# A change to a kernel

A Trainium2 kernel in Tile. Each change is traced through the code before it is run; then its result is given, and at the end why.

## The inputs

From the reference program:

~~~python
kernel_name = 'mk_recurrent_d1_jaxref_r4_34a3f0'
~~~

The reference program's inputs, by name, type and shape:

~~~text
L0_attn_x: float32 [4, 2048, 256]
L0_attn_Wq: float32 [256, 256]
L0_attn_bq: float32 [256]
L0_attn_Wk: float32 [256, 256]
L0_attn_bk: float32 [256]
L0_attn_Wv: float32 [256, 256]
L0_attn_bv: float32 [256]
L0_attn_gamma: float32 [1]
L0_ffn_w_gate: float32 [704, 256]
L0_ffn_w_up: float32 [704, 256]
L0_ffn_w_down: float32 [256, 704]
~~~

## The kernel

This version passes the check below.

~~~python
from contextlib import ExitStack
import concourse.bass as bass
import concourse.tile as tile
from concourse import mybir
from concourse.masks import make_identity
from concourse._compat import with_exitstack
F32 = mybir.dt.float32
BF16 = mybir.dt.bfloat16
F16 = mybir.dt.float16
F32R = mybir.dt.float32r
AF = mybir.ActivationFunctionType
ALU = mybir.AluOpType
AX = mybir.AxisListType
LN_EPS = 1e-5
ATT_EPS = 1e-6
MIN_SCALE = 1e-12
BLK = 16
F16_EXPONENT = 0x7C00
SHORT = 1.0 - 2.0**-13
STEP = 2.0**12
DOWN = 1.0 - 3 * 2.0**-24
@with_exitstack
def kernel_body(
    ctx: ExitStack,
    tc: tile.TileContext,
    x: bass.AP,
    wq: bass.AP,
    bq: bass.AP,
    wk: bass.AP,
    bk: bass.AP,
    wv: bass.AP,
    bv: bass.AP,
    gamma: bass.AP,
    w_gate: bass.AP,
    w_up: bass.AP,
    w_down: bass.AP,
    out: bass.AP,
):
    nc = tc.nc
    B, C, L = x.shape
    FF = w_gate.shape[0]
    P = 128
    T = 2
    GT = T * P
    NG = C // GT
    N = B * NG
    KC = L // P
    NB = FF // 64
    HF = T * FF
    NIC = HF // P
    CB = P // BLK
    NS = NIC + T * L // P
    I32 = mybir.dt.int32
    U16 = mybir.dt.uint16
    ctx.enter_context(tc.manual_schedule())
    const = ctx.enter_context(tc.tile_pool(name="const", bufs=1))
    small = ctx.enter_context(tc.tile_pool(name="small", bufs=3))
    tok = ctx.enter_context(tc.tile_pool(name="tok", bufs=1))
    alg = ctx.enter_context(tc.tile_pool(name="alg", bufs=1))
    ps_tp = ctx.enter_context(tc.tile_pool(name="ps_tp", bufs=2, space=bass.MemoryType.PSUM))
    ps_gu = ctx.enter_context(tc.tile_pool(name="ps_gu", bufs=3, space=bass.MemoryType.PSUM))
    ps_od = ctx.enter_context(tc.tile_pool(name="ps_od", bufs=1, space=bass.MemoryType.PSUM))
    dram = ctx.enter_context(tc.tile_pool(name="dram", bufs=2, space=bass.MemoryType.DRAM))
    ps_at = ctx.enter_context(tc.tile_pool(name="ps_at", bufs=1, space=bass.MemoryType.PSUM))
    ps_gr = ctx.enter_context(tc.tile_pool(name="ps_gr", bufs=1, space=bass.MemoryType.PSUM))
    def group_of(t: bass.AP, n: int) -> bass.AP:
        b, g = divmod(n, NG)
        return t[b, g * GT : (g + 1) * GT, :].rearrange("(p t) d -> p t d", t=T)
    x_sb = {}
    def load_x(n: int):
        if n < N:
            xt = tok.tile([P, T, L], F32, tag="x", name=f"x_{n}", bufs=5)
            nc.sync.dma_start(xt, group_of(x, n))
            x_sb[n] = xt
    x_last = {}
    def reload_x(n: int, tag: str = "xl"):
        if 0 <= n < N:
            x_last[n] = tok.tile([P, T, L], F32, tag=tag, name=f"xl_{n}", bufs=2)
            nc.sync.dma_start(x_last[n], group_of(x, n))
    chunks = [(j0, min(4, NB - j0)) for j0 in range(0, NB, 4)]
    wgu_n = []
    load_x(0)
    for j0, nb in chunks:
        tag, bufs = ("h", 3) if len(wgu_n) < 2 else ("hqt", 1)
        w = tok.tile([P, HF], F32, tag=tag, name=f"wgu_n{j0}", bufs=bufs)
        rows = slice(j0 * 64, (j0 + nb) * 64)
        for p0, part, queue in ((0, w_gate, nc.sync if j0 else nc.scalar), (64, w_up, nc.sync)):
            queue.dma_start(
                w[p0 : p0 + 64, 0 : nb * L].rearrange("p (j k) -> p j k", k=L),
                part[rows, :].rearrange("(j p) k -> p j k", p=64),
            )
        wgu_n.append(w)
        load_x(len(wgu_n))
    wqk_n = const.tile([P, 2, KC, L], F32, tag="wqk_n", name="wqk_n")
    nc.sync.dma_start(wqk_n[:, 0], wq.rearrange("(t p) k -> p t k", p=P))
    nc.sync.dma_start(wqk_n[:, 1], wk.rearrange("(t p) k -> p t k", p=P))
    wv_sb = const.tile([P, KC, L + 2], F32, tag="wv", name="wv_sb")
    for i in range(2):
        o = i * (P + 1)
        nc.sync.dma_start(
            wv_sb[:, :, o : o + P], wv[:, i * P : (i + 1) * P].rearrange("(t p) k -> p t k", p=P)
        )
    bqk_col = const.tile([P, 2 * KC], F32, tag="bqk", name="bqk_col")
    nc.sync.dma_start(bqk_col[:, 0:KC], bq.rearrange("(c p) -> p c", p=P))
    nc.sync.dma_start(bqk_col[:, KC:], bk.rearrange("(c p) -> p c", p=P))
    nc.sync.dma_start(wv_sb[:, :, P], bv.rearrange("(c p) -> p c", p=P))
    gam = const.tile([P, 1], F32, tag="gam", name="gam")
    nc.sync.dma_start(gam, gamma.partition_broadcast(P))
    load_x(4)
    wd_n = tok.tile([P, NS * P], F32, tag="se", name="wd_n", bufs=1)[:, 0:HF]
    nc.sync.dma_start(
        wd_n.rearrange("p (t i) -> p t i", t=KC), w_down.rearrange("(t p) i -> p t i", p=P)
    )
    load_x(5)
    load_x(6)
    ident = const.tile([P, P], F32, tag="ident", name="ident")
    make_identity(nc, ident)
    nc.gpsimd.memset(wv_sb[:, :, L + 1 : L + 2], 1.0)
    xns = []
    for i in range(4):
        xn = const.tile([P, T, L + 1], F32, tag=f"xn{i}", name=f"xn{i}")
        nc.gpsimd.memset(xn[:, :, L : L + 1], 1.0)
        xns.append(xn)
    nc.scalar.activation(small.tile([P, 1], F32, tag="warm", name="warm"), ident[:, 0:1], AF.Silu)
    def largest(sc: bass.AP, src: bass.AP):
        nc.vector.tensor_reduce(
            sc, src.rearrange("p a (n k) -> p a n k", k=BLK), AX.X, ALU.max, apply_absolute_value=True
        )
    def inverse(sc: bass.AP, nm: str, turned=None) -> bass.AP:
        n = sc.shape[1]
        tag = "invw" if turned is None else "inv"
        inv = small.tile([P, NS * CB], F32, tag=tag, name=f"inv_{nm}", bufs=2)[:, 0:n]
        nc.vector.tensor_scalar(sc, sc, 1.0 / 6.0, MIN_SCALE, ALU.mult, ALU.max)
        if turned is None:
            nc.vector.reciprocal(inv, sc)
        else:
            nc.vector.reciprocal(inv.rearrange("p (g b) -> p g b", b=CB), turned)
        return inv
    def over(y: bass.AP, src: bass.AP, inv: bass.AP):
        a, n = src.shape[1], inv.shape[1]
        nc.vector.scalar_tensor_tensor(
            y.rearrange("p (a n k) -> p a n k", a=a, k=BLK),
            src.rearrange("p a (n k) -> p a n k", k=BLK),
            DOWN,
            inv.rearrange("p (a n) -> p a n", a=a).unsqueeze(3).to_broadcast([P, a, n // a, BLK]),
            ALU.mult,
            ALU.mult,
        )
    def scaled(src: bass.AP, y: bass.AP, nm: str, multiplier=nc.vector):
        a = src.shape[1]
        n = y.shape[1] // BLK
        sc = small.tile([P, NIC * CB], F32, tag="sch", name=f"sc_{nm}")[:, 0:n]
        largest(sc, src)
        inv = inverse(sc, nm)
        if multiplier is nc.vector:
            over(y, src, inv)
        else:
            nc.vector.tensor_scalar(inv, inv, DOWN, None, ALU.mult)
            multiplier.tensor_tensor(
                y.rearrange("p (a n k) -> p a n k", a=a, k=BLK),
                src.rearrange("p a (n k) -> p a n k", k=BLK),
                inv.rearrange("p (a n) -> p a n", a=a).unsqueeze(3).to_broadcast([P, a, n // a, BLK]),
                ALU.mult,
            )
        return sc, y, nm
    def short(y: bass.AP, nm: str):
        return short_part(grid_tile(y, nm), y, 0, y.shape[1])
    def grid_tile(y: bass.AP, nm: str):
        return tok.tile([P, NS * P], F16, tag="t", name=f"t_{nm}", bufs=2)[:, 0 : y.shape[1]]
    def short_part(t: bass.AP, y: bass.AP, lo: int, hi: int):
        upper = y.bitcast(BF16).rearrange("p (f two) -> p f two", two=2)[:, :, 1]
        nc.scalar.activation(t[:, lo:hi], upper[:, lo:hi], AF.Copy, scale=1.0 + 2.0**-9)
        return t
    def on_grid(t: bass.AP, nm: str):
        m = tok.tile([P, NS * P], BF16, tag="m", name=f"m_{nm}")[:, 0 : t.shape[1]]
        nc.vector.tensor_scalar(m.bitcast(U16), t.bitcast(U16), F16_EXPONENT, None, ALU.bitwise_and)
        nc.vector.tensor_scalar(m, m.bitcast(F16), 1.0, 96.0, ALU.max, ALU.mult)
        q = t.bitcast(BF16)
        nc.vector.tensor_tensor(q, m, t, ALU.add)
        nc.vector.tensor_tensor(q, q, m, ALU.subtract)
        return q
    def rounded(state, t) -> bass.AP:
        sc, y, nm = state
        q = on_grid(t, nm)
        nc.vector.tensor_tensor(
            y.rearrange("p (n k) -> p n k", k=BLK),
            q.rearrange("p (n k) -> p n k", k=BLK),
            sc.unsqueeze(2).to_broadcast([P, sc.shape[1], BLK]),
            ALU.mult,
        )
        return y
    def inv_sqrt_first(v: bass.AP, nm: str):
        shape = list(v.shape)
        y = small.tile(shape, F32, tag=f"isq_y{shape}", name=f"isq_y_{nm}")
        r = small.tile(shape, F32, tag=f"isq_r{shape}", name=f"isq_r_{nm}")
        nc.vector.tensor_scalar(y.bitcast(I32), v.bitcast(I32), 1, None, ALU.logical_shift_right)
        nc.vector.tensor_scalar(
            y.bitcast(I32), y.bitcast(I32), -1.0, float(0x5F3759DF), ALU.mult, ALU.add
        )
        return y, r
    def inv_sqrt_steps(dst: bass.AP, v: bass.AP, y: bass.AP, r: bass.AP):
        for i in range(3):
            nc.gpsimd.tensor_tensor(r, y, y, ALU.mult)
            nc.gpsimd.tensor_tensor(r, r, v, ALU.mult)
            nc.gpsimd.tensor_scalar(r, r, -0.5, 1.5, ALU.mult, ALU.add)
            nc.gpsimd.tensor_tensor(y if i < 2 else dst, y, r, ALU.mult)
    stats, xnt, xqt, hs, gates = {}, {}, {}, {}, {}
    grams, whole, ready = {}, {}, {}
    def statistics(*ns: int):
        ns = [n for n in ns if n < N]
        if not ns:
            return
        K = T * len(ns)
        mv = small.tile([P, 3 * T, 2], F32, tag="mv", name=f"mv_{ns[0]}")[:, 0:K, :]
        st = small.tile([P, 3 * T, 6], F32, tag="bn", name=f"bn_{ns[0]}", bufs=2)[:, 0:K, :]
        for i, n in enumerate(ns):
            for t in range(T):
                nc.vector.bn_stats(st[:, i * T + t, :], x_sb[n][:, t, :])
        for i in range(K):
            nc.vector.bn_aggr(mv[:, i, :], st[:, i, :])
        ve = small.tile([P, 3 * T], F32, tag="ve", name=f"ve_{ns[0]}", bufs=2)[:, 0:K]
        nc.vector.tensor_scalar(ve, mv[:, :, 1], LN_EPS, None, ALU.add)
        return ns, mv, ve, inv_sqrt_first(ve, f"ln{ns[0]}")
    def deviations(state):
        if state is None:
            return
        ns, mv, ve, first = state
        K = T * len(ns)
        rstd = small.tile([P, 3 * T], F32, tag="rstd", name=f"rstd_{ns[0]}")[:, 0:K]
        shift = small.tile([P, 3 * T], F32, tag="shift", name=f"shift_{ns[0]}")[:, 0:K]
        nc.gpsimd.tensor_scalar(shift, mv[:, :, 0], -1.0, None, ALU.mult)
        inv_sqrt_steps(rstd, ve, *first)
        nc.gpsimd.tensor_tensor(shift, shift, rstd, ALU.mult)
        for i, n in enumerate(ns):
            part = slice(i * T, (i + 1) * T)
            stats[n] = rstd[:, part], shift[:, part]
    def normalize(n: int):
        if n >= N:
            return
        rstd, shift = stats.pop(n)
        for t in range(T):
            nc.scalar.activation(
                xns[n % len(xns)][:, t, 0:L],
                x_sb[n][:, t, :],
                AF.Identity,
                scale=rstd[:, t : t + 1],
                bias=shift[:, t : t + 1],
            )
    def evict(dst: bass.AP, src: bass.AP):
        nc.scalar.copy(dst, src)
    def gram_step(n: int):
        if n >= N:
            return
        b, g = divmod(n, NG)
        if g == 0:
            grams[b] = ps_gr.tile([P, 512], F32, tag="gram", name=f"gram_{b}")
        xn = xns[n % len(xns)]
        for t in range(T):
            for c, o in ((0, 0), (1, L + 1)):
                nc.tensor.matmul(
                    grams[b][:, o : o + L + 1 - c * P],
                    xn[:, t, c * P : (c + 1) * P],
                    xn[:, t, c * P : L + 1],
                    start=(g == 0 and t == 0 and c == 0),
                    stop=(g == NG - 1 and t == T - 1),
                    skip_group_check=True,
                )
    def turn_xn(n: int):
        if n >= N:
            return
        xn = xns[n % len(xns)]
        tp = ps_tp.tile([P, 512], F32, tag="tp", name=f"tp_xn{n}")
        for c in range(KC):
            for t in range(T):
                o = c * GT + t * P
                nc.tensor.transpose(tp[:, o : o + P], xn[:, t, c * P : (c + 1) * P], ident)
        xt = tok.tile([P, KC, GT], F32, tag="xnt", name=f"xnt_{n}", bufs=10)
        evict(xt.rearrange("p c t -> p (c t)"), tp)
        xnt[n] = xt
    def tokens(n: int) -> bass.AP:
        return xns[n % len(xns)][:, :, 0:L]
    def scale_x(n: int):
        y = tok.tile([P, T * L], F32, tag="f", name=f"y_x{n}", bufs=2)
        return scaled(tokens(n), y, f"x{n}")
    HELD = 4
    def turn_xq(n: int, xq: bass.AP):
        tp = ps_tp.tile([P, 512], F32, tag="tp", name=f"tp_xq{n}")
        for o in range(0, T * L, P):
            nc.tensor.transpose(tp[:, o : o + P], xq[:, o : o + P], ident)
        xqt[n] = tok.tile([P, T, KC, P], F32, tag=f"xq{n % 3}", name=f"xqt_{n}", bufs=2)
        evict(xqt[n].rearrange("p t c k -> p (t c k)"), tp)
    scales, spread_sc, turned = {}, {}, {}
    def scale_h(n: int, m: int = N):
        ng = NS if m < N else NIC
        scales[n] = small.tile([P, NS * CB], F32, tag="scs", name=f"scs_{n}", bufs=2)[:, 0 : ng * CB]
        sc = scales[n].rearrange("p (b g) -> p g b", b=CB)
        src = hs.pop(n).rearrange("p (t f) -> p t f", t=T)
        largest(sc[:, 0:NIC, :], src)
        if m < N:
            largest(sc[:, NIC:, :], tokens(m))
        inv = inverse(scales[n], f"h{n}", sc)
        y = tok.tile([P, NS * P], F32, tag="y", name=f"y_h{n}", bufs=1)[:, 0 : ng * P]
        over(y[:, 0:HF], src, inv[:, 0 : NIC * CB])
        if m < N:
            over(y[:, HF:], tokens(m), inv[:, NIC * CB :])
        return y
    def turn_scales(key, tag: str = "se"):
        sc = scales.pop(key)
        n = sc.shape[1]
        tp = ps_tp.tile([P, 512], F32, tag="tp", name=f"tp_sc{key}")
        nc.tensor.transpose(tp[0:n, 0:P], sc, ident)
        st = small.tile([P, P], F32, tag="sct", name=f"sct_{key}", bufs=2)
        evict(st[0:n, :], tp[0:n, 0:P])
        there = dram.tile([NS * CB, P], F32, tag="there", name=f"there_{key}")
        nc.sync.dma_start(there[0:n, :], st[0:n, :])
        most = NS * P if tag == "se" else HF
        se = tok.tile([P, most], F32, tag=tag, name=f"se_{key}", bufs=1 if tag == "se" else 3)[:, 0 : n * BLK]
        nc.sync.dma_start(
            se,
            there[0:n, :]
            .rearrange("(b g) t -> b (g t)", b=CB)
            .unsqueeze(1)
            .to_broadcast([CB, BLK, n * BLK]),
        )
        spread_sc[key] = se
    def turn_q(n: int, q: bass.AP, tag: str = "qt"):
        F = q.shape[1]
        most = NS if tag == "qt" else NIC
        qt = tok.tile([P, most, P], BF16, tag=tag, name=f"qt_{n}", bufs=1 if tag == "qt" else 3)
        nc.sync.dma_start_transpose(qt[:, 0 : F // P, :], q)
        turned[n] = qt.rearrange("p g t -> p (g t)")
    def rescale_x(n: int, key: int):
        f = tok.tile([P, T * L], F32, tag="f", name=f"f_{n}", bufs=2)
        nc.gpsimd.tensor_tensor(f, turned[key][:, HF:], spread_sc[key][:, HF:], ALU.mult)
        return f
    def part(n: int, i: int):
        return tok.tile([P, T * L], F32R, tag=f"xq{i}", name=f"xq{i}_{n}", bufs=2)
    def part_a(n: int, f: bass.AP):
        a = part(n, 0)
        nc.scalar.activation(a, f, AF.Copy, scale=SHORT)
        xqt[n] = [a]
    def part_b(n: int, f: bass.AP):
        b = part(n, 1)
        nc.gpsimd.tensor_tensor(b, f, xqt[n][0].bitcast(F32), ALU.subtract)
        xqt[n].append(b)
    def part_m(n: int):
        a, b = xqt[n]
        m = part(n, 2)
        nc.vector.scalar_tensor_tensor(m, b.bitcast(F32), -STEP, a.bitcast(F32), ALU.mult, ALU.add)
        xqt[n] = [z.rearrange("p (t c k) -> p t c k", t=T, c=KC) for z in (a, b, m)]
    def rescale_h(n: int, lo: int = 0, hi: int = HF):
        if lo == 0:
            ht = tok.tile([P, HF], F32, tag="hqt", name=f"hqt_{n}", bufs=1)
            hqt[n] = ht.rearrange("p (g t) -> p g t", t=P)
        ht = hqt[n].rearrange("p g t -> p (g t)")
        nc.vector.tensor_tensor(ht[:, lo:hi], turned[n][:, lo:hi], spread_sc[n][:, lo:hi], ALU.mult)
        if hi == HF:
            turned.pop(n), spread_sc.pop(n)
    def gu_begin(n: int, t: int, i: int):
        j0, nb = chunks[i]
        if n not in hs:
            hs[n] = tok.tile([P, HF], F32, tag="h", name=f"h_{n}", bufs=3)
        gu = ps_gu.tile([P, 512], F32, tag="gu", name=f"gu_{n}_{t}_{i}")
        if n <= HELD:
            pairs = [(xqt[n][:, t, c, :], wp[i, c][:, 0 : nb * P]) for c in range(KC)]
        else:
            cols = slice(j0 * P, (j0 + nb) * P)
            pairs = [(xqt[n][k][:, t, c, :], wgu[k][:, c, cols]) for k in range(2) for c in range(KC)]
        for k, (x_k, w_k) in enumerate(pairs):
            nc.tensor.matmul(
                gu[:, : nb * P], x_k, w_k, start=(k == 0), stop=(k == len(pairs) - 1), skip_group_check=True
            )
        if n > HELD:
            nc.scalar.activation(gu[:, : nb * P], gu[:, : nb * P], AF.Copy, scale=1.0 + 1.0 / STEP)
        return n, t, i, gu
    def gu_end(state):
        n, t, i, gu = state
        j0, nb = chunks[i]
        if n > HELD:
            cols = slice(j0 * P, (j0 + nb) * P)
            for c in range(KC):
                nc.tensor.matmul(
                    gu[:, : nb * P],
                    xqt[n][2][:, t, c, :],
                    wgu[2][:, c, cols],
                    start=False,
                    stop=(c == KC - 1),
                    skip_group_check=True,
                )
        pair = gu[:, : nb * P].rearrange("p (j s f) -> p j s f", s=2, f=64)
        si = tok.tile([P, 4, 64], F32, tag="si", name=f"si_{n}_{t}_{i}", bufs=3)
        nc.scalar.activation(si[:, :nb, :], pair[:, :, 0, :], AF.Silu)
        up = tok.tile([P, 4, 64], F32, tag="up", name=f"up_{n}_{t}_{i}", bufs=3)
        nc.scalar.copy(up[:, :nb, :], pair[:, :, 1, :])
        o = t * FF + j0 * 64
        nc.gpsimd.tensor_tensor(
            hs[n][:, o : o + nb * 64],
            si[:, :nb, :].rearrange("p j f -> p (j f)"),
            up[:, :nb, :].rearrange("p j f -> p (j f)"),
            ALU.mult,
        )
    def gate_up(n: int, t: int, i: int):
        gu_end(gu_begin(n, t, i))
    hqt, ods = {}, {}
    def down(n: int, part: int, parts: int = 2, banks=None):
        half = NIC // T
        t, i = divmod(part, parts)
        if n not in ods:
            ods[n] = ps_od.tile([P, T, L], F32, tag="od", name=f"dn_{n}")
        size = (half + 1) // parts
        for i in range(i * size, (i + 1) * size):
            nc.tensor.matmul(
                ods[n][:, t, :],
                hqt[n][:, t * half + i, :],
                wdt[:, t * (half + 1) + i, :],
                start=(i == 0),
                stop=(i == half),
            )
    def gate_of(n: int):
        gates[n] = tok.tile([P, T, L], F32, tag="gate", name=f"gate_{n}", bufs=6)
        nc.scalar.activation(gates[n], ods.pop(n), AF.Silu)
        hqt.pop(n)
    zero = alg.tile([P, 512], BF16, tag="zero", name="zero")
    nc.gpsimd.memset(zero, 0.0)
    opened = {}
    def open_bank(pool, tag: str):
        od = pool.tile([P, 512], F32, tag=tag, name=f"zero_{tag}")
        nc.tensor.matmul(od, zero[:, 0:P], zero, start=True, stop=True)
        opened[tag] = od
    def keep_busy(count: int):
        for _ in range(count):
            nc.tensor.matmul(opened["at"], zero[:, 0:P], zero, start=True, stop=True)
    def preset(n: int, pool=ps_at, tag: str = "at"):
        m_b = whole[n // NG][1]
        ready[n] = pool.tile([P, T, L], F32, tag=tag, name=f"at_{n}")
        nc.scalar.copy(ready[n], m_b.unsqueeze(1).to_broadcast([P, T, L]))
    def attend(n: int):
        M = whole[n // NG][0]
        xt = xnt.pop(n)
        for t in range(T):
            for c in range(KC):
                nc.tensor.matmul(
                    ready[n][:, t, :],
                    xt[:, c, t * P : (t + 1) * P],
                    M[:, c, :],
                    start=False,
                    stop=(c == KC - 1),
                    skip_group_check=True,
                )
    def gated(n: int, od):
        nc.vector.tensor_tensor(gates[n], gates[n], od, ALU.mult)
    def finish(n: int, adder):
        if n < 0:
            return
        gate = gates.pop(n)
        adder.tensor_tensor(gate, gate, x_last.pop(n), ALU.add)
        to_store.append((n, gate))
    to_store = []
    def store():
        while to_store:
            n, gate = to_store.pop()
            nc.sync.dma_start(group_of(out, n), gate)
    def spread_rows(dst: bass.AP, t: bass.AP, nm: str):
        ps = ps_tp.tile([P, 512], F32, tag="tp", name=f"pb_{nm}")
        for c in range(KC):
            nc.tensor.transpose(
                ps[:, c * P : (c + 1) * P], t[:, c : c + 1].to_broadcast([P, P]), ident
            )
        evict(dst, ps[:, 0:L])
    def attention(b: int):
        gram = grams[b]
        S = alg.tile([P, KC, L + 1], F32, tag="S", name=f"S_{b}")
        evict(S[:, 0, :], gram[:, 0 : L + 1])
        evict(S[:, 1, P : L + 1], gram[:, L + 1 : L + 2 + P])
        yield
        ps = ps_tp.tile([P, 512], F32, tag="tp", name=f"pS_{b}")
        nc.tensor.transpose(ps[:, 0:P], S[:, 0, P:L], ident)
        evict(S[:, 1, 0:P], ps[:, 0:P])
        u_b = alg.tile([P, L], F32, tag="row", name=f"ub_{b}", bufs=2)
        spread_rows(u_b, S[:, :, L], f"u{b}")
        yield
        n2 = small.tile([P, 2 * KC], F32, tag="n2", name=f"n2_{b}", bufs=1)
        ru = small.tile([P, 2 * KC], F32, tag="ru", name=f"ru_{b}", bufs=1)
        Q = alg.tile([P, KC, L], F32, tag="Q", name=f"Q_{b}")
        yield
        xs = []
        for i, (pool, tag) in enumerate(
            ((ps_tp, "tp"), (ps_tp, "tp"), (ps_gu, "gu"), (ps_od, "od"))
        ):
            ps = pool.tile([P, 512], F32, tag=tag, name=f"px_{b}_{i}")
            for k in range(KC):
                nc.tensor.matmul(
                    ps[:, 0 : L + 1],
                    wqkt[:, k, i * P : (i + 1) * P],
                    S[:, k, :],
                    start=(k == 0),
                    stop=(k == KC - 1),
                )
            xs.append(ps)
        yield
        for i, ps in enumerate(xs):
            s, t = divmod(i, KC)
            prod = alg.tile([P, L], F32, tag="prod", name=f"prod_{b}_{i}")
            nc.vector.scalar_tensor_tensor(
                prod,
                ps[:, 0:L],
                1.0,
                wqk_n[:, s, t, :],
                ALU.mult,
                ALU.mult,
                accum_out=n2[:, i : i + 1],
            )
            nc.vector.tensor_copy(ru[:, i : i + 1], ps[:, L : L + 1])
            if s == 0:
                nc.vector.scalar_tensor_tensor(
                    Q[:, t, :], u_b, bqk_col[:, i : i + 1], ps[:, 0:L], ALU.mult, ALU.add
                )
        r = small.tile([P, 2 * KC], F32, tag="r", name=f"r_{b}", bufs=1)
        nc.vector.tensor_tensor(r, ru, nb_col, ALU.add)
        nc.vector.tensor_tensor(ru, ru, r, ALU.add)
        nc.vector.tensor_tensor(ru, ru, bqk_col, ALU.mult)
        nc.vector.tensor_tensor(n2, n2, ru, ALU.add)
        inv = small.tile([P, 2 * KC], F32, tag="invn", name=f"inv_{b}", bufs=1)
        first = inv_sqrt_first(n2, f"n{b}")
        yield
        yield
        inv_sqrt_steps(inv, n2, *first)
        nc.gpsimd.tensor_tensor(r, r, inv, ALU.mult)
        yield
        for t in range(KC):
            nc.vector.tensor_scalar(Q[:, t, :], Q[:, t, :], inv[:, t : t + 1], None, ALU.mult)
        yield
        ps = ps_tp.tile([P, KC, L], F32, tag="tp", name=f"pq_{b}")
        for k in range(KC):
            for t in range(KC):
                nc.tensor.transpose(
                    ps[:, k, t * P : (t + 1) * P], Q[:, t, k * P : (k + 1) * P], ident
                )
        R = alg.tile([P, KC, L], F32, tag="S", name=f"R_{b}")
        evict(R, ps)
        yield
        yield
        r_b = alg.tile([P, L], F32, tag="row", name=f"rb_{b}", bufs=2)
        spread_rows(r_b, r[:, 0:KC], f"r{b}")
        ps = ps_od.tile([P, KC, L], F32, tag="od", name=f"pa_{b}")
        for c in range(KC):
            j = slice(L + c * P, L + (c + 1) * P)
            for k in range(KC):
                nc.tensor.matmul(
                    ps[:, c, :], wqkt[:, k, j], R[:, k, :], start=(k == 0), stop=(k == KC - 1)
                )
        yield
        G1 = alg.tile([P, KC, L], F32, tag="G1", name=f"G1_{b}")
        for c in range(KC):
            i = KC + c
            nc.vector.scalar_tensor_tensor(
                G1[:, c, :], r_b, bqk_col[:, i : i + 1], ps[:, c, :], ALU.mult, ALU.add
            )
            nc.vector.tensor_scalar(
                G1[:, c, :], G1[:, c, :], inv[:, i : i + 1], 1.0, ALU.mult, ALU.add
            )
        yield
        pts = []
        for t in range(KC):
            ps = ps_tp.tile([P, 512], F32, tag="tp", name=f"pm_{b}_{t}")
            for k in range(KC):
                nc.tensor.matmul(
                    ps[:, 0 : L + 2],
                    G1[:, k, t * P : (t + 1) * P],
                    wv_sb[:, k, :],
                    start=(k == 0),
                    stop=(k == KC - 1),
                )
            pts.append(ps)
        tg = small.tile([P, KC], F32, tag="tg", name=f"tg_{b}", bufs=1)
        for t, ps in enumerate(pts):
            nc.vector.scalar_tensor_tensor(
                tg[:, t : t + 1], r[:, t : t + 1], ATT_EPS, ps[:, L + 1 : L + 2], ALU.mult, ALU.add
            )
        nc.vector.reciprocal(tg, tg)
        nc.vector.tensor_scalar(tg, tg, gam, None, ALU.mult)
        MT = alg.tile([P, KC, L + 1], F32, tag="Q", name=f"MT_{b}")
        for t, ps in enumerate(pts):
            d = slice(t * (P + 1), t * (P + 1) + P)
            rest = slice(0, P + 1) if t else slice(P, L + 1)
            nc.vector.scalar_tensor_tensor(
                MT[:, t, d], ps[:, d], tg[:, t : t + 1], ident, ALU.mult, ALU.add
            )
            nc.vector.tensor_scalar(MT[:, t, rest], ps[:, rest], tg[:, t : t + 1], None, ALU.mult)
        yield
        ps = ps_tp.tile([P, KC, L], F32, tag="tp", name=f"pM_{b}")
        for k in range(KC):
            o = k * (P + 1)
            for t in range(KC):
                nc.tensor.transpose(ps[:, k, t * P : (t + 1) * P], MT[:, t, o : o + P], ident)
        M = alg.tile([P, KC, L], F32, tag="M", name=f"M_{b}", bufs=2)
        evict(M, ps)
        m_b = alg.tile([P, L], F32, tag="mrow", name=f"mb_{b}", bufs=2)
        spread_rows(m_b, MT[:, :, P], f"m{b}")
        whole[b] = M, m_b
    wgu = [const.tile([P, KC, NB * P], F32R, tag=f"wgu{i}", name=f"wgu{i}") for i in range(3)]
    wp = {}
    def scale_gu(i: int, multiplier):
        y = wgu_n[i][:, 0 : chunks[i][1] * L]
        return scaled(y.unsqueeze(1), y, f"gu{i}", multiplier)
    def turn_gu(i: int, wz):
        j0, nb = chunks[i]
        for c in range(KC):
            tp = ps_tp.tile([P, 512], F32, tag="tp", name=f"tp_gu{j0}_{c}")
            for j in range(nb):
                nc.tensor.transpose(
                    tp[:, j * P : (j + 1) * P], wz[:, j * L + c * P : j * L + (c + 1) * P], ident
                )
            wp[i, c] = tok.tile([P, 512], F32, tag="gate", name=f"wp_{i}_{c}", bufs=6)
            evict(wp[i, c][:, : nb * P], tp[:, : nb * P])
    def split_gu(i: int, tag: str = "y"):
        j0, nb = chunks[i]
        cols = slice(j0 * P, (j0 + nb) * P)
        if tag == "y":
            rest = tok.tile([P, NS * P], F32, tag=tag, name=f"rest_{i}", bufs=1)
            rest = [rest[:, c * 512 : c * 512 + nb * P] for c in range(KC)]
        else:
            rest = [tok.tile([P, T * L], F32, tag=tag, name=f"rest_{i}_{c}", bufs=6)[:, 0 : nb * P] for c in range(KC)]
        c_, d_, m_ = ([w[:, c, cols] for c in range(KC)] for w in wgu)
        for c in range(KC):
            nc.scalar.activation(c_[c], wp[i, c][:, 0 : nb * P], AF.Copy, scale=SHORT)
            nc.gpsimd.tensor_tensor(rest[c], wp[i, c][:, 0 : nb * P], c_[c].bitcast(F32), ALU.subtract)
        yield
        for c in range(KC):
            nc.scalar.activation(d_[c], rest[c], AF.Copy, scale=STEP)
            nc.gpsimd.tensor_tensor(rest[c], d_[c].bitcast(F32), c_[c].bitcast(F32), ALU.subtract)
        yield
        for c in range(KC):
            nc.scalar.activation(m_[c], rest[c], AF.Copy, scale=1.0 / STEP)
        yield
    wdt = const.tile([P, NIC + 1, L], F32, tag="wdt", name="wdt")
    def turn_d(wdz):
        half = NIC // T
        H = P // 2
        ends = small.tile([P, KC, P], F32, tag="ends", name="ends", bufs=1)
        w3 = wdz.rearrange("p (t f) -> p t f", t=KC)
        nc.scalar.copy(ends[:, :, 0:H], w3[:, :, FF - H : FF])
        nc.scalar.copy(ends[:, :, H:P], w3[:, :, 0:H])
        nc.gpsimd.memset(wdt[H:P, half, :], 0.0)
        nc.gpsimd.memset(wdt[0:H, half + 1, :], 0.0)
        for i in range(0, NIC - 1, 2):
            tp = ps_tp.tile([P, 512], F32, tag="tp", name=f"tp_d{i}")
            at = [i + k if i + k < half else i + k + 2 for k in range(2)]
            for k in range(2):
                f0 = at[k] * P if at[k] < half else (at[k] - half - 2) * P + H
                for t in range(KC):
                    nc.tensor.transpose(
                        tp[:, k * L + t * P : k * L + (t + 1) * P], w3[:, t, f0 : f0 + P], ident
                    )
            if at[1] == at[0] + 1:
                evict(wdt[:, at[0] : at[0] + 2, :].rearrange("p i n -> p (i n)"), tp)
            else:
                for k in range(2):
                    evict(wdt[:, at[k], :], tp[:, k * L : (k + 1) * L])
            yield
        tp = ps_tp.tile([P, 512], F32, tag="tp", name="tp_d")
        for t in range(KC):
            nc.tensor.transpose(tp[:, t * P : (t + 1) * P], ends[:, t, :], ident)
        evict(wdt[0:H, half, :], tp[0:H, 0:L])
        evict(wdt[H:P, half + 1, :], tp[H:P, 0:L])
        yield
    wqkt = const.tile([P, KC, 2 * L], F32, tag="wqkt", name="wqkt")
    def turn_qk():
        for c in range(KC):
            tp = ps_tp.tile([P, 512], F32, tag="tp", name=f"tp_qk{c}")
            for s in range(2):
                for t in range(KC):
                    o = s * L + t * P
                    nc.tensor.transpose(
                        tp[:, o : o + P], wqk_n[:, s, t, c * P : (c + 1) * P], ident
                    )
            evict(wqkt[:, c, :], tp)
    nb_col = const.tile([P, 2 * KC], F32, tag="nb", name="nb_col")
    def spread_biases():
        nc.gpsimd.tensor_scalar(nb_col, bqk_col, float(C), None, ALU.mult)
    def short_of(state):
        return short(state[1], state[2])
    def pieces(n: int, i: int):
        for t in range(T):
            gate_up(n, t, i)
    open_bank(ps_at, "at")
    deviations(statistics(0))
    w0 = scale_gu(0, nc.vector)
    normalize(0)
    tw = short_of(w0)
    moments = statistics(1)
    s_x = scale_x(0)
    deviations(moments)
    tx = short_of(s_x)
    gram_step(0)
    turn_xn(0)
    keep_busy(9)
    wz = rounded(w0, tw)
    normalize(1)
    xz = rounded(s_x, tx)
    turn_gu(0, wz)
    turn_xq(0, xz)
    w1 = scale_gu(1, nc.gpsimd)
    s_x = scale_x(1)
    moments = statistics(2)
    gate_up(0, 0, 0)
    tx = short_of(s_x)
    tw = short_of(w1)
    gate_up(0, 1, 0)
    deviations(moments)
    gram_step(1)
    turn_xn(1)
    keep_busy(5)
    turn_xq(1, rounded(s_x, tx))
    w2 = scale_gu(2, nc.gpsimd)
    pieces(1, 0)
    wz = rounded(w1, tw)
    normalize(2)
    tw = short_of(w2)
    turn_gu(1, wz)
    moments = statistics(3)
    s_x = scale_x(2)
    deviations(moments)
    tx = short_of(s_x)
    gram_step(2)
    turn_xn(2)
    pieces(0, 1)
    wz = rounded(w2, tw)
    normalize(3)
    pieces(1, 1)
    turn_xq(2, rounded(s_x, tx))
    s_x = scale_x(3)
    tx = short_of(s_x)
    moments = statistics(4, 5, 6)
    pieces(2, 0)
    gram_step(3)
    turn_xn(3)
    xz = rounded(s_x, tx)
    deviations(moments)
    turn_gu(2, wz)
    wd = scaled(wd_n.unsqueeze(1), wd_n, "d")
    pieces(2, 1)
    normalize(4)
    pieces(0, 2)
    td = short_of(wd)
    turn_xq(3, xz)
    s_x = scale_x(4)
    tx = short_of(s_x)
    parts = split_gu(0)
    next(parts)
    pieces(1, 2)
    next(parts)
    wdz = rounded(wd, td)
    turn_qk()
    wd_turns = turn_d(wdz)
    next(parts)
    parts = split_gu(1)
    next(parts)
    pieces(2, 2)
    next(parts)
    load_x(7)
    load_x(8)
    next(parts)
    y_h = scale_h(0)
    normalize(5)
    gate_up(3, 0, 0)
    next(wd_turns)
    next(wd_turns)
    gate_up(3, 1, 0)
    th = short(y_h, "h0")
    next(wd_turns)
    next(wd_turns)
    gram_step(4)
    turn_xn(4)
    for _ in wd_turns:
        pass
    turn_scales(0)
    turn_xq(4, rounded(s_x, tx))
    turn_q(0, on_grid(th, "h0"))
    gate_up(3, 0, 1)
    gate_up(3, 1, 1)
    y_h = scale_h(1, 5)
    th = short(y_h, "h1")
    spread_biases()
    gate_up(3, 0, 2)
    gate_up(3, 1, 2)
    gram_step(5)
    turn_xn(5)
    turn_scales(1)
    rescale_h(0)
    turn_q(1, on_grid(th, "h1"))
    load_x(9)
    normalize(6)
    moments = statistics(7, 8)
    att = None
    def turn():
        if att:
            next(att, None)
    def close(f: int):
        gated(f, ready.pop(f))
        finish(f, nc.gpsimd)
    for s in range(3, N - 1):
        load_x(s + 7)
        reload_x(s - 6)
        f = s - 7
        more_x = s + 3 < N
        parts_x = 4 < s + 2 < N
        pairs = [(s + 1, t, i) for i in range(len(chunks)) for t in range(T)]
        if s % 2:
            deviations(moments)
        turn()
        u0 = gu_begin(*pairs[0])
        if f >= 0:
            preset(f)
        gram_step(s + 3)
        if more_x and (s + 3) % NG == NG - 1:
            att = attention((s + 3) // NG)
        turn()
        y_h = scale_h(s - 1, s + 3)
        th = grid_tile(y_h, f"h{s - 1}")
        u1 = gu_begin(*pairs[1])
        gu_end(u0)
        if s == 3:
            parts = split_gu(2, "gate")
            next(parts)
        u2 = gu_begin(*pairs[2])
        gu_end(u1)
        if parts_x:
            xs = rescale_x(s + 2, s - 2)
        if s == 3:
            next(parts)
            for q in range(2 * T):
                down(0, q)
            gate_of(0)
        if f >= 0:
            attend(f)
        turn_xn(s + 3)
        short_part(th, y_h, 0, FF)
        u3 = gu_begin(*pairs[3])
        gu_end(u2)
        short_part(th, y_h, FF, HF)
        turn()
        rescale_h(s - 2)
        if more_x:
            short_part(th, y_h, HF, NS * P)
        if parts_x:
            part_a(s + 2, xs)
        if f >= 0:
            close(f)
        u4 = gu_begin(*pairs[4])
        gu_end(u3)
        turn_scales(s - 1)
        down(s - 2, 0)
        u5 = gu_begin(*pairs[5])
        gu_end(u4)
        if parts_x:
            part_b(s + 2, xs)
        down(s - 2, 1)
        turn_q(s - 1, on_grid(th, f"h{s - 1}"))
        turn()
        gu_end(u5)
        if s == 3:
            next(parts)
        down(s - 2, 2)
        down(s - 2, 3)
        gate_of(s - 2)
        store()
        if parts_x:
            part_m(s + 2)
        normalize(s + 4)
        if s % 2 == 0:
            moments = statistics(s + 5, s + 6)
        turn()
    n = N - 1
    f = n - 7
    for _ in att:
        pass
    y_h = scale_h(n - 1)
    th = short(y_h, f"h{n - 1}")
    turn_scales(n - 1, "h")
    banks = (ps_at, "at"), (ps_gr, "gram"), (ps_gu, "gu"), (ps_gu, "gu"), (ps_gu, "gu")
    for bank in banks[1:]:
        open_bank(*bank)
    reload_x(f + 1)
    reload_x(f + 2, "f")
    for i in range(f + 3, N):
        x_last[i] = x_sb[i]
    for i in range(5):
        preset(f + i, *banks[i])
    for i in range(5):
        attend(f + i)
    close(f)
    close(f + 1)
    store()
    turn_q(n - 1, on_grid(th, f"h{n - 1}"), "h")
    rescale_h(n - 2)
    y_h = scale_h(n)
    th = short(y_h, f"h{n}")
    preset(f + 5, *banks[0])
    turn_scales(n)
    for q in range(2 * T):
        down(n - 2, q)
    gate_of(n - 2)
    close(f + 2)
    store()
    turn_q(n, on_grid(th, f"h{n}"))
    close(f + 3)
    close(f + 4)
    store()
    rescale_h(n - 1)
    preset(f + 6, *banks[1])
    preset(f + 7, *banks[2])
    attend(f + 5)
    for q in range(2 * T):
        down(n - 1, q)
    gate_of(n - 1)
    close(f + 5)
    store()
    attend(f + 6)
    attend(f + 7)
    rescale_h(n, 0, (NIC // T + 1) * P)
    rescale_h(n, (NIC // T + 1) * P)
    close(f + 6)
    store()
    gate = tok.tile([P, T, L], F32, tag="gate", name=f"gate_{n}", bufs=6)
    for t in range(T):
        for q in range(2):
            down(n, t * 2 + q)
        nc.scalar.activation(gate[:, t, :], ods[n][:, t, :], AF.Silu)
        nc.vector.tensor_tensor(gate[:, t, :], gate[:, t, :], ready[n][:, t, :], ALU.mult)
        nc.vector.tensor_tensor(gate[:, t, :], gate[:, t, :], x_last[n][:, t, :], ALU.add)
        nc.sync.dma_start(group_of(out, n)[:, t, :], gate[:, t, :])
_INS = [
    'L0_attn_x',
    'L0_attn_Wq',
    'L0_attn_bq',
    'L0_attn_Wk',
    'L0_attn_bk',
    'L0_attn_Wv',
    'L0_attn_bv',
    'L0_attn_gamma',
    'L0_ffn_w_gate',
    'L0_ffn_w_up',
    'L0_ffn_w_down',
]
_OUTS = [((4, 2048, 256), 'float32')]
def kernel(**inputs):
    import numpy as _np
    import concourse.bacc as _bacc
    import concourse.tile as _tile
    from concourse import mybir as _mybir
    from concourse.bass_utils import run_bass_kernel_spmd as _run
    nc = _bacc.Bacc("TRN2", target_bir_lowering=False, num_devices=1)
    arrays, args = {}, []
    for name in _INS:
        a = _np.ascontiguousarray(inputs[name])
        arrays[f"in_{name}_dram"] = a
        args.append(nc.dram_tensor(f"in_{name}_dram", a.shape, _mybir.dt.from_np(a.dtype), kind="ExternalInput").ap())
    for i, (shape, dtype) in enumerate(_OUTS):
        dt = _mybir.dt.from_np(_np.dtype(dtype))
        args.append(nc.dram_tensor(f"out_{i}_dram", shape, dt, kind="ExternalOutput").ap())
    with _tile.TileContext(nc) as tc:
        kernel_body(tc, *args)
    r = _run(nc, [arrays], core_ids=[0])
    got = tuple(r.results[0][f"out_{i}_dram"] for i in range(len(_OUTS)))
    return got[0]
~~~

## The check

Each version is built for the chip and then run in the instruction-level simulator with its race detector on. The run must end, and the outputs must be finite and agree with the reference within bounds. A version can fail by a data race, a semaphore race, a deadlock, NaN or inf, wrong values, a read of memory that it has not written, or a refusal by the build. The simulator fills memory that was never written with NaN and refuses most reads of bytes that still belong to an earlier tile. Tile gives a tile its slot at its first write; tiles of one tag take their slots in the order in which the code first writes them, while other ready work may be reordered; a deadlock over slots is found when the kernel is built.

## Change 1, to the kernel above

~~~diff
--- before.py
+++ after.py
@@ -434,19 +434,17 @@
         m_b = whole[n // NG][1]
         ready[n] = pool.tile([P, T, L], F32, tag=tag, name=f"at_{n}")
         nc.scalar.copy(ready[n], m_b.unsqueeze(1).to_broadcast([P, T, L]))
-    def attend(n: int):
+    def attend(n: int, t: int):
         M = whole[n // NG][0]
-        xt = xnt.pop(n)
-        for t in range(T):
-            for c in range(KC):
-                nc.tensor.matmul(
-                    ready[n][:, t, :],
-                    xt[:, c, t * P : (t + 1) * P],
-                    M[:, c, :],
-                    start=False,
-                    stop=(c == KC - 1),
-                    skip_group_check=True,
-                )
+        for c in range(KC):
+            nc.tensor.matmul(
+                ready[n][:, t, :],
+                xnt[n][:, c, t * P : (t + 1) * P],
+                M[:, c, :],
+                start=False,
+                stop=(c == KC - 1),
+                skip_group_check=True,
+            )
     def gated(n: int, od):
         nc.vector.tensor_tensor(gates[n], gates[n], od, ALU.mult)
     def finish(n: int, adder):
@@ -823,6 +821,8 @@
         if s == 3:
             parts = split_gu(2, "gate")
             next(parts)
+        if f >= 0:
+            attend(f, 0)
         u2 = gu_begin(*pairs[2])
         gu_end(u1)
         if parts_x:
@@ -833,7 +833,7 @@
                 down(0, q)
             gate_of(0)
         if f >= 0:
-            attend(f)
+            attend(f, 1)
         turn_xn(s + 3)
         short_part(th, y_h, 0, FF)
         u3 = gu_begin(*pairs[3])
@@ -843,16 +843,17 @@
         rescale_h(s - 2)
         if more_x:
             short_part(th, y_h, HF, NS * P)
+        u4 = gu_begin(*pairs[4])
+        gu_end(u3)
         if parts_x:
             part_a(s + 2, xs)
         if f >= 0:
             close(f)
-        u4 = gu_begin(*pairs[4])
-        gu_end(u3)
         turn_scales(s - 1)
-        down(s - 2, 0)
         u5 = gu_begin(*pairs[5])
         gu_end(u4)
+        normalize(s + 4)
+        down(s - 2, 0)
         if parts_x:
             part_b(s + 2, xs)
         down(s - 2, 1)
@@ -867,7 +868,6 @@
         store()
         if parts_x:
             part_m(s + 2)
-        normalize(s + 4)
         if s % 2 == 0:
             moments = statistics(s + 5, s + 6)
         turn()
@@ -888,7 +888,8 @@
     for i in range(5):
         preset(f + i, *banks[i])
     for i in range(5):
-        attend(f + i)
+        attend(f + i, 0)
+        attend(f + i, 1)
     close(f)
     close(f + 1)
     store()
@@ -910,14 +911,17 @@
     rescale_h(n - 1)
     preset(f + 6, *banks[1])
     preset(f + 7, *banks[2])
-    attend(f + 5)
+    attend(f + 5, 0)
+    attend(f + 5, 1)
     for q in range(2 * T):
         down(n - 1, q)
     gate_of(n - 1)
     close(f + 5)
     store()
-    attend(f + 6)
-    attend(f + 7)
+    attend(f + 6, 0)
+    attend(f + 6, 1)
+    attend(f + 7, 0)
+    attend(f + 7, 1)
     rescale_h(n, 0, (NIC // T + 1) * P)
     rescale_h(n, (NIC // T + 1) * P)
     close(f + 6)
~~~

### Trace

1. The diff, hunk by hunk.
- `attend(n)` becomes `attend(n, t)`. It issues two matmuls per call instead of four and reads `xnt[n]` without `pop`.
- In the loop, `attend(f, 0)` is added before `u2`. It touches the "at" bank (`ps_at`, one buffer), `xnt`, `M`.
- The old `attend(f)` becomes `attend(f, 1)` in place.
- `u4` and `gu_end(u3)` move above `part_a` and `close(f)`: `gu` banks, tags `si`, `up`, `xq0`.
- `down(s - 2, 0)` moves below `u5` and `gu_end(u4)`: `od` bank, `hqt`.
- `normalize(s + 4)` moves from after `part_m` to before `down(s - 2, 0)`: `xns`, `stats`, `x_sb`.
- Each tail `attend` becomes two calls.

2. Sizes: x is [4, 2048, 256], so T=2, KC=2, NG=8, N=32. The loop runs s=3..30. f=s-7 first reaches 0 at s=7; a middle trip s=15 has f=8; the last, s=30, has f=23. The tail has n=31 and f=24.

3. Does the split attend cover each output exactly once? For f=0, `attend(0, 0)` writes `ready[0][:, 0, :]` with c=0 and 1, and `attend(0, 1)` writes t=1. The tail calls both halves for 24 to 28, then 29, 30 and 31. That is the old set of sums, with the same slice `t * P : (t + 1) * P`.

4. Does the missing `pop` hold a slot of `xnt` (bufs=10)? `xnt_{s+3}` takes the slot of `xnt_{s-7}`, which is f. At s=7 that is xnt_10 after xnt_0. The last reader is now `attend(f, 1)`, and `turn_xn(s + 3)` follows it on the next line. A dictionary entry alone does not keep a tile: Tile releases after all accessors, and `x_sb`, also never popped, serves tag `x` with 32 loads in 5 slots. A new `xnt[n]` has its own key, so no stale name is read.

5. Is the early half reading something not yet there? `preset(f)` stands after `u0`, before the second `turn()`, so `ready[f]` and its ACT copy precede `attend(f, 0)`. `whole[0]` is needed by s=7. `attention(0)` is made at s=4 when (4+3)%8 is 7; its segments run at s=4 turns 2 to 5, s=5 turns 1 to 5 and s=6 turns 1 to 5. Counting the yields, px is in s=4 turn 5, pq in s=5 turn 5, `pa` in s=6 turn 2, G1 in turn 3, the M product in turn 4 and `whole[0]` in s=6 turn 5. No `turn()` call moved, so this is in place.

6. Accumulation bits in the "at" bank: the PSUM page of the Trainium skill states that a matmul without `first_mm` adds where the bit is set, and that ScalarE writes leave bits alone. `open_bank(ps_at, "at")` and `keep_busy` set all 512 columns with `start=True`, and no later start touches that bank. The new `u2` between the halves starts in a `gu` bank, a different one (2+3+1+1+1 = 8 banks). The seed from `preset` is therefore added to in both halves.

7. Could the bank collide? `gated(f, ...)` on VectorE reads all of `ready[f]` after both halves, and the next `preset` needs the single slot released by that read. Tile emits these waits. Moving `close` later in the text changes no such edge. VectorE's own order stays `rescale_h`, `gated`, `on_grid`, since `gu_begin` and `gu_end` put nothing there.

8. The `gu` tag, three buffers: u3 takes u0's slot, u4 takes u1's, u5 takes u2's; each was ended before. At the new place `u4` still follows `gu_end(u2)`. The attention tile px of tag `gu` is made in turn 5 of s=4 and read in turn 1 of s=5, outside u0 to u5. Tags `si` and `up` are written in the same order.

9. Does `part_a` now come too late? Its consumers in this trip are `part_b` after `gu_end(u4)` and `part_m` near the end; `part_a` still precedes both. The slot of `xq0` for s+2 was used by token group s, whose matmuls were in trip s-1. `u4` reads `xqt[s + 1]`, another group.

10. The `od` tag has one buffer, so a turn between its opening and `gate_of` must not want it. `down(s - 2, 0)` was between turns 3 and 4 and still is. Attention wants `od` in turn 5 at s=4 (read in turn 1 of s=5) and turn 2 at s=6 (read in turn 3). At s=4 `gate_of` precedes turn 5; at s=6 turn 3 precedes the opening. In text order part 0 precedes part 1, so its `start` stays first for t=0.

11. Is `normalize(s + 4)` too early for its statistics? At s=3, `deviations(moments)` at the top fills stats for 7 and 8; normalize(7) pops 7. At s=4 it pops 8. The `statistics(9, 10)` of s=4 is turned at the top of s=5, which needs 9. At s=27, group 31 comes from `statistics(31, 32)` of s=26; from s=28 the call returns. `deviations` on GpSimd comes before any `gu_end` of the trip, so ACT waiting on it closes no cycle.

12. Write-after-read on `xns`: normalize(s+4) writes `xns[s % 4]`, with four tiles. At s=3 that is xns[3], last holding group 3, read by `gram_step(3)`, `turn_xn(3)`, `scale_x(3)` before the loop. At s=15, group 15 was read by `gram_step`, `scale_h` and `turn_xn` in s=12. The current trip reads `xns[(s + 3) % 4]`, another tile. The ones column L is not written.

13. Its input `x_sb[s + 4]` was loaded in trip s-3 or the prologue (up to 9), and its slot is taken by group s+9, loaded in trip s+2. The data is there.

14. Tag `gate` at s=3 is tight: six wp tiles, two rest tiles, then gate_0 in wp[1,0]'s slot, whose last reader is u3. ACT waits there for PE; u3 needs only u0's `gu` slot, already ended. These lines did not move relative to one another, so ACT goes on. gate_1 comes after u4 and u5 as before.

15. Sync queue order: `turn_scales`, `turn_q`, `store` keep their sequence. `close` still fills `to_store` before `store()`.

16. Forecast: nothing found fails. The riskiest new access is the earlier `normalize(s + 4)` overwrite of `xns[s % 4]`, closed by the four-tile `xns` with its readers in trip s-3; next the split `attend`, closed by `turn_xn(s + 3)` following `attend(f, 1)`. The version should pass.

Verdict before the run: it passes the check (chance of passing: 93 in 100).

### Result

The version passed the check.

## Why change 1 passed

A near version deadlocked:

~~~text
DeadlockException: Deadlock detected!
Tile xnt_10_1774 (needed by I-1775, InstTensorCopy from kernel.py::250) is waiting for a slot of tag 'xnt' of pool 'tok' (bufs=10); all of that tag's slots are held by xnt_0_234, xnt_1_352, xnt_2_466, xnt_3_576, xnt_4_813, xnt_5_907, xnt_6_1001, xnt_7_1150, xnt_8_1377, xnt_9_1558.
If the tiles on a line above must be live at the same time, raise bufs= for their tag or give some of them another tag.
  line 966, in kernel: with _tile.TileContext(nc) as tc:
~~~

From that version to this one:

~~~diff
--- before.py
+++ after.py
@@ -822,5 +822,6 @@
             parts = split_gu(2, "gate")
             next(parts)
-        turn_xn(s + 3)
+        if f >= 0:
+            attend(f, 0)
         u2 = gu_begin(*pairs[2])
         gu_end(u1)
@@ -833,11 +834,10 @@
             gate_of(0)
         if f >= 0:
-            attend(f, 0)
+            attend(f, 1)
+        turn_xn(s + 3)
         short_part(th, y_h, 0, FF)
         u3 = gu_begin(*pairs[3])
         gu_end(u2)
         short_part(th, y_h, FF, HF)
-        if f >= 0:
-            attend(f, 1)
         turn()
         rescale_h(s - 2)
~~~

The place where the near version failed is tag `xnt`, which has ten slots (`bufs=10`). In trip s=7, `turn_xn(s + 3)` creates `xnt_10`, the eleventh tile, so it needs the slot of `xnt_0`. Its readers end with `attend(0, 1)`, since f = s - 7 = 0. This version writes `attend(f, 1)` directly before `turn_xn(s + 3)`, so every reader of `xnt_0` precedes the write that needs its slot. The kernel before the change had the same protection: the whole `attend(f)` stood there.

The near version had `turn_xn(s + 3)` before `u2` and both attends after it. Its message names `xnt_10_1774` waiting in an `InstTensorCopy`, which fits the `evict` in `turn_xn`, with the slots held by `xnt_0` to `xnt_9`. The message does not spell out the cycle. Likely, the copy blocks ScalarE; the scaling of `u2` by `nc.scalar.activation` stands behind it; the matmuls of `gu_end(u2)` wait for that scaling, and `attend(0, 1)` stands behind them on TensorE.

The deciding rule comes from the code's order and the message: a slot comes free only after the old tile's last reader, so that reader must not be made to wait, through the engines' queues, for the new tile's first write. The build found it, so no program reached a chip.

The trace in hindsight. The forecast was right, and step 4 decided it: it found xnt_10 replacing xnt_0 at s=7 and closed it with `attend(f, 1)` before `turn_xn(s + 3)`. The near version's deadlock confirms that this was the live risk.

Step 9 is false for two trips: "The slot of `xq0` for s+2 was used by token group s". The tag's order is xqt_0, xqt_3, then groups 5, 6, 7, with two slots, so at s=3 it was group 0 and at s=4 group 3. It holds from s=5. Both early groups had their gate and up matmuls before the loop, so the conclusion stands.

The pass settles, in the simulator, the doubts on the early `normalize` and the split accumulation.

To carry over. When a change splits or moves the readers of a tile whose tag is fully occupied, find the first write that needs its slot and check that the last reader of the oldest tile stands before it in the code, or, where it stands after, that nothing makes it wait for that write, as with `gate_0` and u3 in step 14.
